# A change to a kernel

A Trainium2 kernel in raw Bass. Each change is traced through the code before it is run; then its result is given, and at the end why.

## The inputs

The reference program's inputs, by name, type and shape:

~~~text
x: float32 [2, 64, 1024]
ctx_4096: float32 [2, 1024, 1024]
L0_xattn_x1_scale: float32 [1]
L0_xattn_x1_zp: float32 [1]
L0_xattn_x2_scale: float32 [1]
L0_xattn_x2_zp: float32 [1]
L0_attn_in_proj_w: float32 [18560, 1024]
L0_attn_conv_w: float32 [10240, 1, 4]
L0_attn_conv_b: float32 [10240]
L0_attn_dt_bias: float32 [128]
L0_attn_A_log: float32 [128]
L0_attn_D: float32 [128]
L0_attn_norm_w: float32 [8192]
L0_attn_out_proj_w: float32 [1024, 8192]
L0_ffn_base_W: float32 [1024, 1024]
L0_ffn_router_W: float32 [8, 1024]
L0_ffn_lora_A: float32 [8, 1024, 16]
L0_ffn_lora_B: float32 [8, 16, 1024]
L1_xattn_W_lin1: float32 [128, 512]
L1_xattn_b_lin1: float32 [128]
L1_xattn_W_lin2: float32 [128, 512]
L1_xattn_b_lin2: float32 [128]
L1_xattn_W_conv1: float32 [64, 128]
L1_xattn_W_conv2: float32 [128, 128]
L1_xattn_W_conv3: float32 [64, 256]
L1_attn_weight: float32 [1024, 1024]
L1_attn_mask: int32 [1024, 1024]
L1_ffn_w12: float32 [2048, 1024]
L1_ffn_b12: float32 [2048]
L1_ffn_w3: float32 [1024, 1024]
L1_ffn_b3: float32 [1024]
~~~

## The kernel

This version passes the check below. Parts that the changes do not touch are left out, as marked.

~~~python
from contextlib import ExitStack
import concourse.bass as bass
from concourse import mybir
F32 = mybir.dt.float32
F16 = mybir.dt.float16
BF16 = mybir.dt.bfloat16
I32 = mybir.dt.int32
ALU = mybir.AluOpType
ACT = mybir.ActivationFunctionType
AX = mybir.AxisListType.X
P = 128
B, L, D = 2, 64, 1024
T = B * L
KC = D // P
HALF = 512
EPS = 1e-5
HOLD = 5
# ... lines 18 to 20 left out
NH, HD, NG, NS, CK = 128, 64, 8, 128, 4
DIN = NH * HD
GH = NH // NG
GB = DIN // NG // P
NBLK = DIN // P
NE, RANK = 8, 16
ER = NE * RANK
N = 1024
C = 64
NM = 4
WIN = 10
NHEAD = 4
CH = C // NHEAD
NT = N // P
# ... lines 35 to 42 left out
    def sem(self, name):
        return self.ctx.enter_context(self.nc.semaphore(name))
SPLIT_NORM = 3
class Norm:
    def __init__(self, k, nth):
        self.stat, self.std, self.turned, self.copied = k.norm_stat, k.norm_std, k.norm_turned, k.norm_copied
        self.stats = lambda count: 6 * nth + count
        self.stds = nth + 1
        self.turns = lambda count: 2 * nth - 2 + count
        self.copies = 2 * nth if nth < SPLIT_NORM else 2 * nth - 2
def norm_statistics(nc, k, n, half):
    nc.vector.bn_stats(k.bn[:, half, :], k.x[:, half * HALF:(half + 1) * HALF]).then_inc(n.stat, 1)
# ... lines 55 to 63 left out
def hold_clock(nc, k, bank, count):
    for _ in range(count):
        nc.tensor.matmul(k.ps[:, bank, 0:P], k.ident[:, :], k.ident[:, :], start=True, stop=True)
# ... lines 67 to 84 left out
def stage_quantised_product(nc, k, dr):
    CHUNKS, BUFS, KPC = 8, 8, 2
    with ExitStack() as ctx:
# ... lines 88 to 101 left out
        s_x, s_sc, s_co = k.sem("q_x_in"), k.sem("q_scales_in"), k.sem("q_coords_in")
# ... lines 103 to 113 left out
        def _(sp):
# ... lines 115 to 120 left out
            for c in range(CHUNKS):
                if c >= BUFS:
                    sp.wait_ge(s_q2, c - BUFS + 1)
                b, kc = c // (CHUNKS // B), c % (CHUNKS // B) * KPC
# ... lines 125 to 148 left out
        def _(v):
# ... lines 150 to 178 left out
            for c in range(CHUNKS):
                b, kc = c // (CHUNKS // B), c % (CHUNKS // B) * KPC
# ... lines 181 to 184 left out
                nc.vector.tensor_scalar(q2[:, b, kc:kc + KPC, :], buf, ROUND, ROUND + QMID, ALU.add, ALU.subtract).then_inc(s_q2, 1)
# ... lines 186 to 217 left out
        def _(pe):
# ... lines 219 to 223 left out
            for c in range(KC):
# ... lines 225 to 228 left out
            for c in range(CHUNKS):
                b, k0 = c // (CHUNKS // B), c % (CHUNKS // B) * KPC
                pe.wait_ge(s_q2, c + 1)
                for to, left in ((csum, lambda kc: onesz[:, b, :]), (acc, lambda kc: q1z[:, b, kc, :])):
                    for kc in range(k0, k0 + KPC):
                        first, last = b == 0 and kc == 0, b == B - 1 and kc == KC - 1
                        for h in range(2):
# ... lines 236 to 242 stand in the diff
class SortKeys:
    def __init__(self, nc, v, k, w, s_key, s_ext, s_allmax):
# ... lines 245 to 254 left out
        vec, w = self.nc.vector, self.w
# ... lines 256 to 258 left out
        vec, w, link = self.nc.vector, self.w, self.link
# ... lines 260 to 278 left out
        vec, link = self.nc.vector, self.link
# ... lines 280 to 292 left out
    def finish(self):
        vec, w, link = self.nc.vector, self.w, self.link
# ... lines 295 to 298 left out
        link(vec.scalar_tensor_tensor(out=t1, in0=X[2], scalar=1, in1=X[2], op0=SHR, op1=XOR))
# ... lines 300 to 310 left out
        key = w.key[:, :].rearrange("p (k g) -> p k g", k=2)
        link(vec.scalar_tensor_tensor(out=key, in0=axis(0), scalar=2, in1=axis(2), op0=SHL, op1=OR))
        link(vec.scalar_tensor_tensor(out=key, in0=axis(1), scalar=1, in1=key, op0=SHL, op1=OR))
        top_bit = 1 << (3 * BITS - 1)
        link(vec.tensor_scalar(w.spread[:, 0:NM * B * NT], w.key[:, :], top_bit, 1, AND, SHL))
        link(vec.scalar_tensor_tensor(out=self.k.keys[:, :].bitcast(I32), in0=w.key[:, :], scalar=top_bit,
                                      in1=w.spread[:, 0:NM * B * NT], op0=XOR, op1=OR))
        vec.transpose(w.rows[:, :], self.k.keys[:, :]).then_inc(self.s_key, 1)
# ... lines 319 to 321 left out
def stage_mixer(nc, k, dr):
    TP = L + CK - 1
    NPAR = CK + 3
    G0 = 5
    with ExitStack() as ctx:
        sb = lambda name, shape, dt=F32: k.sb(name, shape, dt, ctx)
        xpad = sb("xpad", [P, GB, B, TP])
        xc = sb("xc", [P, GB, T])
# ... lines 330 to 354 left out
        w.spread, w.key = sb("w_spread", [P, 192], I32), sb("w_key", [P, 64], I32)
        w.rows = sb("w_rows", [P, NM * B * NT])
        sem = lambda name: k.sem(f"m_{name}")
        s_par, s_const, s_const0 = sem("params_in"), sem("const"), sem("const0")
        s_proj, s_evac = sem("proj"), sem("evac")
# ... lines 360 to 365 left out
        s_rk, s_msum = sem("rank_step"), sem("mask_sum")
        s_rhs, s_seg, s_dec, s_M = sem("seg_rhs"), sem("seg"), sem("decay"), sem("M")
        s_xT, s_xs, s_Y, s_z = sem("x_turned"), sem("xs"), sem("Y"), sem("z")
        s_pg, s_y, s_ysq, s_yn = sem("parg"), sem("y"), sem("ysq"), sem("yn")
        s_sq = sem("ysq_sum")
        s_var, s_out, s_std, s_rs, s_xup = sem("var"), sem("out"), sem("group_std"), sem("group_rs"), sem("x_updated")
        n = Norm(k, 1)
        keyd = nc.dram_tensor("keys_scratch", [NM * B, N], F32).ap()
        ps = k.ps
        def chunk(j):
            return k.ring[:, 4 * j:4 * j + 4, :] if j < 4 else k.wt[:, 4 * j - 16:4 * j - 12, :]
        block = ctx.enter_context(nc.Block())
        @block.sync
        def _(sp):
# ... lines 380 to 382 left out
            def load_xg(g, q, first):
                if first:
                    sp.wait_ge(s_proj, q + 2)
                else:
                    sp.wait_ge(s_proj, 4 * g + 2 + q)
                blk = g * GB + 4 * (q % 2) + (NBLK if q < 2 else 0)
                src = dr["w_in"][bass.ds(blk, 4)] if not first else dr["w_in"][blk:blk + 4]
                sp.dma_start(chunk(q), src.rearrange("j p c -> p j c")).then_inc(k.ring_in[q], 16)
            def load_out(g, h, first):
                if first:
                    if h == 0:
                        sp.wait_ge(s_proj, 1)
                else:
                    sp.wait_ge(s_out, 2 * g - 1 + h)
                blk = g * GB + 4 * h
                src = dr["w_out"][blk:blk + 4] if first else dr["w_out"][bass.ds(blk, 4)]
                sp.dma_start(chunk(4 + h), src.rearrange("j p c -> p j c")).then_inc(k.ring_in[4 + h], 16)
# ... lines 400 to 405 left out
            for i in range(2):
                sp.dma_start(k.cloud.lin_n[:, i], dr[f"lin_n{i + 1}"]).then_inc(k.lin_in, 16)
                sp.dma_start(k.cloud.lin_c[:, i], dr[f"lin_c{i + 1}"]).then_inc(k.lin_in, 16)
                sp.dma_start(k.cloud.conv[:, i], dr[f"conv_t{i + 1}"]).then_inc(k.lin_in, 16)
                sp.dma_start(k.cloud.blin[:, i], dr[f"b_lin{i + 1}"]).then_inc(k.lin_in, 16)
            with sp.Fori(1, NG - 1) as g:
                for q in range(4):
                    load_xg(g + 1, q, False)
# ... lines 414 to 427 stand in the diff
                bank = q % 2
                for j in range(blocks):
                    for kc in range(KC):
                        mm = nc.tensor.matmul(ps[:, bank, j * T:(j + 1) * T], weights[:, j, kc * P:(kc + 1) * P],
                                              k.hT[:, kc, :], start=kc == 0, stop=kc == KC - 1)
                mm.then_inc(s_proj, 1)
            pe.wait_ge(k.ring_in[4], 16)
            project(k.wt, 0, 1)
            for j in range(4):
                if j >= 1:
                    pe.wait_ge(s_evac, j)
                pe.wait_ge(k.ring_in[j], 16)
                project(chunk(j), 1 + j, 4)
            pe.wait_ge(s_dt, 15)
            nc.tensor.transpose(ps[:, 2, 0:P], dtq[:, :], k.ident[:, :])
            nc.tensor.transpose(ps[:, 2, P:2 * P], dta[:, :], k.ident[:, :]).then_inc(s_dtt, 1)
# ... lines 444 to 460 stand in the diff
                    pe.wait_ge(s_dtc, 2)
                else:
# ... lines 463 to 467 left out
            def group(g, first, final=False):
                if not first:
                    segments(g, first)
                for q in range(4):
                    pe.wait_ge(s_evac, 4 * g + G0 + q - 1)
                    pe.wait_ge(k.ring_in[q], 16 * (g + 2))
# ... lines 474 to 501 left out
                for h in range(GH):
                    for b in range(B):
                        rows = slice(b * L, (b + 1) * L)
                        mm = nc.tensor.matmul(ps[h % 2 * HD:(h % 2 + 1) * HD, 4 + b, h // 2 * L:(h // 2 + 1) * L],
                                              xs[rows, h * HD:(h + 1) * HD], MT[rows, h, :], start=True, stop=True)
                mm.then_inc(s_Y, 1)
                if final:
                    out_projection(g - 1, 1, yn, None)
            pe.wait_ge(s_const, 9)
            group(0, True)
            with pe.Fori(1, NG - 1) as g:
# ... lines 513 to 519 stand in the diff
            norm_scalar(nc, act, k, n)
            norm_copy_scalar(nc, act, k, n)
            act.wait_ge(s_par, 48)
            nc.scalar.activation(ea[:, :], hp[:, 1:2], ACT.Exp).then_inc(s_dtr, 1)
            act.wait_ge(s_proj, 1)
# ... lines 525 to 528 left out
            def pad(bank, half):
# ... lines 530 to 533 left out
            def silu(dst, half, c):
                act.wait_ge(s_cv, 16 * c)
                nc.scalar.activation(dst, xc[:, 4 * half:4 * half + 4, :], ACT.Silu).then_inc(s_silu, 1)
            for j in range(4):
                act.wait_ge(s_proj, 2 + j)
# ... lines 539 to 545 left out
            def after_out(g):
                act.wait_ge(s_var, g + 1)
                nc.scalar.activation(gstd[:, :], ps[:, 4, 0:1], ACT.Sqrt, bias=k.eps[:, 0:1], scale=1.0 / (GB * P)).then_inc(s_std, 1)
# ... lines 549 to 554 left out
            def group(g, first, final=False):
                if not first:
                    decays(g, first)
                for h in range(2):
                    act.wait_ge(s_proj, 4 * g + G0 + h + 1)
# ... lines 560 to 563 left out
                for h in range(2):
                    act.wait_ge(s_proj, 4 * g + G0 + 2 + h + 1)
# ... lines 566 to 589 left out
        def _(v):
# ... lines 591 to 643 left out
            def rank(g):
# ... lines 645 to 661 left out
                vec.tensor_reduce(k.msum[:, bass.ds(g * 32, 32)], mchunk[:, :].rearrange("p (b c) -> p b c", c=32), AX,
# ... lines 663 to 666 left out
            def after_out(g, bank=6):
                v.wait_ge(s_rs, g + 1)
                v.wait_ge(s_out, 2 * g + 2)
                if not (isinstance(g, int) and g == 0):
# ... lines 671 to 676 stand in the diff
                if not first:
                    v.wait_ge(s_yn, 2 * g)
                vec.tensor_copy(parg[:, :, :].rearrange("p j c -> p (j c)"), par[:, bass.ds(g, 1), :].rearrange("p a c -> p (a c)")).then_inc(s_pg, 1)
                v.wait_ge(s_pg, g + 1)
                for h in range(2):
                    v.wait_ge(s_evac, 4 * g + G0 + h + 1)
# ... lines 683 to 717 left out
            with v.Fori(1, NG - 1) as g:
                group(g, False)
            group(NG - 1, False, True)
            rank(NG - 1)
            after_out(NG - 2)
# ... lines 723 to 731 stand in the diff
            gp.memset(tri_le[:, :], 1.0).then_inc(s_const0, 1)
            gp.memset(tri_gt[:, :], 0.0).then_inc(s_const0, 1)
# ... lines 734 to 737 left out
            gp.affine_select(out=tri_s[:, :], in_=tri_s[:, :], compare_op=ALU.is_gt, fill=0.0, base=0,
                             pattern=[[-1, P]], channel_multiplier=1).then_inc(s_const, 1)
            pool.wait_ge(s_const, 3)
            for b in range(B):
                rows, cols = slice(b * L, (b + 1) * L), slice(b * L, (b + 1) * L)
# ... lines 743 to 745 left out
                gp.memset(tri_gt[rows, cols], 1.0).then_inc(s_const, 1)
# ... lines 747 to 785 left out
            for q in range(4):
                pool.dma_start(bass.AP(tensor=keyd.tensor, offset=keyd.offset + q * row, ap=[[P, row], [row * P, 2], [1, row]]),
                               w.rows[q * row:(q + 1) * row, :].rearrange("c (a p) -> c a p", a=2)).then_inc(s_kd, 16)
# ... lines 789 to 799 left out
def stage_lora_experts(nc, k, dr):
    SCALING = 2.0
    with ExitStack() as ctx:
        sb = lambda name, shape, dt=F32: k.sb(name, shape, dt, ctx)
        prob, nmax, esum, ersum = sb("prob", [P, NE]), sb("nmax", [P, 1]), sb("esum", [P, 1]), sb("ersum", [P, 1])
        gt, eq, before = sb("gt", [P, NE, NE]), sb("eq", [P, NE, NE]), sb("before", [P, NE, NE])
        place, wsel = sb("place", [P, NE]), sb("wsel", [P, NE])
        mid, midT = sb("mid", [P, ER]), sb("midT", [P, T])
        sem = lambda name: k.sem(f"e_{name}")
        s_c, s_lr, s_base, s_exp, s_r = sem("const"), sem("logits"), sem("base"), sem("exp"), sem("route")
        s_mt, s_mc, s_out, s_x = sem("mid_turned"), sem("mid_copied"), sem("out"), sem("x")
        n = Norm(k, 2)
        ps = k.ps
        lar = k.ring[:, 8:10, :].rearrange("p a c -> p (a c)")[:, 0:KC * (ER + NE)].rearrange("p (k e) -> p k e", k=KC)
        block = ctx.enter_context(nc.Block())
        @block.sync
        def _(sp):
            sp.dma_start(k.wt[:, :, :], dr["wt"]).then_inc(k.wt_in, 16)
        @block.tensor
        def _(pe):
            hold_clock(nc, k, 7, HOLD)
            norm_tensor(nc, pe, k, n)
            pe.wait_ge(n.copied, n.copies)
            pe.wait_ge(k.moe_in, 48)
# ... lines 824 to 839 stand in the diff
            norm_copy_scalar(nc, act, k, n)
            act.wait_ge(s_r, 1)
            nc.scalar.activation(prob[:, :], ps[:, 2, ER:ER + NE], ACT.Exp, bias=nmax[:, 0:1], accum_out=esum[:, 0:1]).then_inc(s_exp, 1)
            act.wait_ge(s_mt, 1)
            nc.scalar.copy(midT[:, :], ps[:, 5, 0:P]).then_inc(s_mc, 1)
            load_root(nc, k)
        @block.vector
        def _(v):
# ... lines 848 to 880 left out
            for c in range(2):
                cols = slice(c * HALF, (c + 1) * HALF)
                v.wait_ge(s_out, c + 1)
# ... lines 884 to 892 left out
def stage_sparse_linear_and_ffn(nc, k, dr, out):
    MB = D // P
    with ExitStack() as ctx:
# ... lines 896 to 900 left out
        sem = lambda name: k.sem(f"f_{name}")
        s_w12 = [sem(f"w12_in{i}") for i in range(4)]
        s_b, s_c = sem("bias_in"), sem("const")
        s_sp, s_x, s_up, s_gate, s_x4, s_out, s_fin, s_store = (sem(i) for i in ("sparse", "x", "up", "gate", "x4", "out", "fin", "stored"))
        n5, n6 = Norm(k, 4), Norm(k, 5)
        ps = k.ps
        block = ctx.enter_context(nc.Block())
        @block.sync
        def _(sp):
            sp.dma_start(b12[:, :], dr["b12"]).then_inc(s_b, 16)
            sp.dma_start(b3[:, :], dr["L1_ffn_b3"].rearrange("(a d) -> a d", a=1)).then_inc(s_b, 16)
            for i in range(4):
                for half in range(2):
                    blk = half * MB + 2 * i
# ... lines 915 to 990 left out
STEP, TRIO = 24, 3
STEPS = -(-N // STEP)
LEAD = WIN // 2
# ... lines 994 to 1000 left out
PERMS = 10
PRODUCTS = NM * B * NT
# ... lines 1003 to 1007 left out
PARTS_AND_WEIGHTS = 2 + B + 1 + 5 + B
# ... lines 1009 to 1022 left out
        self.conv_d, self.blocks = k.sb("conv3_diagonal", [P, 2, P], F32), k.sb("blocks", [P, P], F32)
        self.f16 = k.sb("f16", [P, N + STEP], F16)
        self.WC = [k.sb("WC1", [P, 3, P], BF16), k.sb("WC2", [P, 2, P], BF16)]
        self.lin_n, self.lin_c = k.sb("lin_n", [P, 2, 2, P], F32), k.sb("lin_c", [P, 2, NM, P], F32)
        self.conv, self.blin = k.sb("conv_t", [P, 2, P], F32), k.sb("b_lin", [P, 2, 1], F32)
        self.filled, self.shaped = k.sem("c_filled"), k.sem("c_shaped")
def cloud_constants(nc, pool, k, c):
# ... lines 1030 to 1034 left out
    gp.iota(c.iota[:, :], [[1, N]], base=0, channel_multiplier=0, allow_small_or_imprecise_dtypes=True).then_inc(c.filled, 1)
    pool.wait_ge(c.filled, 12)
    for q in range(4):
        gp.memset(c.blocks[32 * q:32 * q + 32, 32 * q:32 * q + 32], 1.0).then_inc(c.filled, 1)
    pool.wait_ge(c.filled, 16)
    made = 0
    for r in range(2):
        half = slice(r * C, (r + 1) * C)
        for m, cnt, value in ((c.rows_u[half, :].rearrange("p (s i) -> p s i", i=32), 4, 1.0), (c.cols_v[half, :, :], SLOTS, FAR)):
            gp.affine_select(out=m, in_=m, compare_op=ALU.is_ge, fill=0.0, base=0, pattern=[[0, cnt], [1, m.shape[2]]],
                             channel_multiplier=-WIN).then_inc(c.shaped, 1)
            pool.wait_ge(c.shaped, made + 1)
            gp.affine_select(out=m, in_=m, compare_op=ALU.is_ge, fill=0.0, base=WIN - 1, pattern=[[0, cnt], [-1, m.shape[2]]],
                             channel_multiplier=WIN).then_inc(c.shaped, 1)
            pool.wait_ge(c.shaped, made + 2)
            gp.affine_select(out=m, in_=m, compare_op=ALU.is_ge, fill=value, base=30, pattern=[[0, cnt], [0, m.shape[2]]],
                             channel_multiplier=-1).then_inc(c.shaped, 1)
            pool.wait_ge(c.shaped, made + 3)
            gp.affine_select(out=m, in_=m, compare_op=ALU.is_ge, fill=0.0, base=31, pattern=[[0, cnt], [0, m.shape[2]]],
# ... lines 1054 to 1059 stand in the diff
        made = k.cloud
        self.iota, self.X, self.PP, self.rows_u, self.cols_v = made.iota, made.X, made.PP, made.rows_u, made.cols_v
        self.conv_d, self.blocks, self.f16, self.WC = made.conv_d, made.blocks, made.f16, made.WC
        slots = lambda first, count: k.ring[:, first:first + count, :].rearrange("p a n -> p (a n)")
        self.perm = k.perm
# ... lines 1065 to 1067 left out
        self.W = N + WIN - 1 - LEAD
        self.fsT = sb("sortedT", [P, 4, self.W])
        self.pre = sb("first_windows", [P, 4, LEAD, WIN])
        self.fTr = k.ring[:, 0:4, :]
# ... lines 1072 to 1076 left out
        self.XR = [x.rearrange("p (s d) -> p s d", s=SLOTS) for x in (slots(7 + u // 2, 1).bitcast(F16)[:, u % 2 * N:(u % 2 + 1) * N] for u in range(PHASES))]
        self.OT = [sb(f"OT{u}", [P, 2, B, COLS]) for u in range(2)]
# ... lines 1079 to 1085 stand in the diff
        self.f1, self.f2 = k.ring[:, 4, :], k.ring[:, 5:7, :]
        self.lin_n, self.lin_c, self.conv, self.blin = made.lin_n, made.lin_c, made.conv, made.blin
        self.conv_2, self.flag = sb("conv3_last", [P, C]), sb("block_flags", [P, KC * 32])
# ... lines 1089 to 1091 left out
def stage_cloud_layer(nc, k, dr, c, layer):
    O = C * layer
    nb = 1 if layer == 1 else B
    with ExitStack() as ctx:
        sem = lambda name: k.sem(f"c{layer}_{name}")
# ... lines 1097 to 1105 stand in the diff
        turned_order = [(half, a) for half in range(2) for a in range(2)]
        (s_X, s_S, s_max, s_sub, s_E, s_den, s_P, s_hi, s_lo, s_turned, s_xt, s_XR, s_PV, s_O, s_H, s_red) = c.step_sems
        t0 = STEPS * (layer - 1)
        s_PT = c.placed
        def placed(it, ph):
# ... lines 1111 to 1119 stand in the diff
        turns = n.turns if n else lambda count: count
        WC = c.WC[layer - 1]
        src = k.h if layer == 1 else c.f1
        ps = k.ps
        xt = [ps[:, bank, :].bitcast(F16) for bank in XT_BANK]
        block = ctx.enter_context(nc.Block())
        def walk(eng, body):
            for it in range(FIRST):
                body(it, lambda lag, it=it: (it - lag, (it - lag) % PHASES))
            with eng.Fori(FIRST // PHASES, (STEPS - LAST) // PHASES) as four:
# ... lines 1130 to 1134 left out
        draining = lambda it: isinstance(it, int) and it >= STEPS - LAST
        after = lambda it, lag: not isinstance(it, int) or it >= lag
        @block.sync
        def _(sp):
# ... lines 1139 to 1141 left out
            if layer == 1:
                sp.dma_start(c.conv_2[:, :], dr["conv3_last"]).then_inc(c.conv3_in, 16)
                for b in range(B):
                    rows = slice(b * C, (b + 1) * C)
                    sp.dma_start(c.conv_d[rows, :, rows], dr["conv3_diag"]).then_inc(c.conv3_in, 16)
            if layer == 1:
                sp.wait_ge(n.stat, n.stats(6))
            for a in range(2):
                for b in range(B):
                    for r in range(2):
                        for m in range(NM):
                            at, to = b * C + (a * 2 + r) * CH, r * C + m * CH
                            sp.dma_start(c.fTr[to:to + CH, a * B + b, :], src[at:at + CH, :]).then_inc(s_cc, 16)
            if layer == 2:
                sp.wait_ge(s_f16, f160 + 2)
                for to in range(2):
                    for b in range(B):
                        sp.dma_start(c.both[to * C:(to + 1) * C, b, :], c.f16[b * C:(b + 1) * C, :]).then_inc(s_both, 16)
            def place(it, ph):
# ... lines 1161 to 1163 left out
                sp.wait_ge(s_turned, t0 + it + 1)
                if draining(it):
                    sp.wait_ge(s_PV, t0 + it - 1)
                for q in range(4):
                    quad = slice(32 * q, 32 * q + 32)
                    sp.dma_start(c.PT[u][quad, q], c.PC[u][quad]).then_inc(s_PT[u], 16)
            walk(sp, lambda it, lagged: place(*lagged(0)))
# ... lines 1171 to 1187 stand in the diff
                for i in halves:
                    for j in range(4):
                        mm = nc.tensor.transpose(ps[:, i, j * P:(j + 1) * P], src[:, (4 * i + j) * P:(4 * i + j + 1) * P], k.ident[:, :])
                    mm.then_inc(s_turn, 1)
            hold_clock(nc, k, 5, 2 * HOLD)
            for i, (b, m) in enumerate(order):
                if i >= 2:
                    pe.wait_ge(s_row, row0 + i - 1)
                for at in range(NT):
                    j = i * NT + at
                    t = sort_order(layer, j)[2]
                    if i == 0 and at in (0, NT // 2):
                        pe.wait_ge(s_wc, wc0 + (1 if at == 0 else 2))
                    if j >= PERMS:
                        pe.wait_ge(s_perm, perm0 + j - PERMS + 1)
# ... lines 1203 to 1207 left out
                    mm.then_inc(s_ord, 1)
                if i % NM == NM - 1:
                    pe.wait_ge(s_row, row0 + i + 1)
                    for n_turned, (half, a) in enumerate(turned_order):
                        g = i // NM * 4 + n_turned
                        if g >= 2:
                            pe.wait_ge(s_sc, sc0 + g - 1)
                        for j in range(4):
                            mm = nc.tensor.transpose(ps[:, 2 + g % 2, j * P:(j + 1) * P], c.fsg[:, 4 * half + j, a * P:(a + 1) * P], k.ident[:, :])
                        mm.then_inc(s_st, 1)
            pe.wait_ge(s_wc, wc0 + PARTS_AND_WEIGHTS)
            if layer == 1:
                pe.wait_ge(s_f16, f160 + 2)
            else:
                pe.wait_ge(s_both, 16 * 2 * B)
            def scores(it, ph):
                if not inside(it):
                    return
                pe.wait_ge(s_X, t0 + it + 1)
                if after(it, 1):
                    pe.wait_ge(s_sub, t0 + it)
# ... lines 1229 to 1242 left out
            def rows(it, ph):
# ... lines 1244 to 1253 left out
            def weighted_rows(it, ph):
# ... lines 1255 to 1257 left out
                pe.wait_ge(s_XR, t0 + it + 1)
                if after(it, 1):
                    pe.wait_ge(s_O, t0 + it)
# ... lines 1261 to 1269 left out
            def linear(it, ph):
                if not inside(it):
                    return
                if after(it, 2):
                    pe.wait_ge(s_red, t0 + it - 1)
                pe.wait_ge(s_O, t0 + it + 1)
# ... lines 1276 to 1290 left out
            def step(it, lagged):
                scores(*lagged(0))
                rows(*lagged(0))
                if isinstance(it, int) and 1 <= it < LINEAR_LAG:
                    hold_clock(nc, k, H_BANK + 1, 2 * HOLD)
# ... lines 1296 to 1298 left out
            if layer == 2:
                pe.wait_ge(c.conv3_in, 16 * (1 + B))
                pe.wait_ge(s_sub, t0 + STEPS)
                for half in range(2):
                    cols = slice(half * HALF, (half + 1) * HALF)
                    nc.tensor.matmul(ps[:, half, :], c.conv_d[:, 0, :], k.h[:, cols], start=True, stop=False)
# ... lines 1305 to 1310 stand in the diff
            sc = nc.scalar
            if layer == 1:
                norm_scalar(nc, act, k, n)
            for made, half in enumerate(halves):
                act.wait_ge(s_turn, turns(made + 1))
                sc.mul(c.spl[:, 0, 4 * half:4 * half + 4, :], ps[:, half, :].rearrange("p (c t) -> p c t", t=P), SCALE).then_inc(s_spl, 1)
            if n:
                act.wait_ge(n.stat, n.stats(6))
            sc.copy(c.f16[:, 0:N], src[:, :]).then_inc(s_f16, 1)
            sc.copy(c.f16[:, N:N + LEAD], src[:, 0:LEAD]).then_inc(s_f16, 1)
            for i, (b, m) in enumerate(order):
                act.wait_ge(s_ord, ord0 + NT * (i + 1))
                if i == NM:
                    act.wait_ge(s_st, st0 + 4)
                sc.mul(fcopy(c.fsg[:, :, m * CH:], [[2 * P, NT], [C, NHEAD], [1, CH]]),
                       ps[:, (i + halves[0]) % 2, :].rearrange("p (t h c) -> p t h c", t=NT, h=NHEAD), 1 / SCALE).then_inc(s_row, 1)
                if i % NM == NM - 1:
                    for n_turned, (half, a) in enumerate(turned_order):
                        g = i // NM * 4 + n_turned
                        act.wait_ge(s_st, st0 + g + 1)
                        sc.copy(c.fsT[:, a * B + b, half * HALF:(half + 1) * HALF], ps[:, 2 + g % 2, :]).then_inc(s_sc, 1)
            def unload(it, ph):
                if not inside(it):
                    return
                act.wait_ge(s_PV, t0 + it + 1)
                if after(it, 2):
                    act.wait_ge(s_H, t0 + it - 1)
                sc.copy(c.OT[ph % 2][:, :, :, :].rearrange("p a b n -> p a (b n)"), ps[:, O_BANK:O_BANK + 2, 0:2 * COLS]).then_inc(s_O, 1)
            def copy_rows(it, ph):
                if not inside(it):
                    return
                act.wait_ge(s_xt, t0 + it + 1)
                sc.copy(c.XR[ph][:, :, :].rearrange("p s d -> p (s d)"), xt[ph % 2]).then_inc(s_XR, 1)
            def high_part(it, ph):
                if not inside(it):
                    return
                act.wait_ge(s_P, t0 + it + 1)
                if after(it, 2):
                    act.wait_ge(s_turned, t0 + it - 1)
                sc.copy(c.PP[ph % 2][:, :, 0:ROWS, 0], c.S[ph % 2][:, :, :]).then_inc(s_hi, 1)
            def exponentials(it, ph):
                if not inside(it):
                    return
                act.wait_ge(s_sub, t0 + it + 1)
                S = c.S[ph % 2][:, :, :].rearrange("p s i -> p (s i)")
                sc.activation(S, S, ACT.Exp, scale=float((NM * CH) ** -0.5)).then_inc(s_E, 1)
# ... lines 1357 to 1362 left out
            for b in range(nb):
                act.wait_ge(s_end, nb)
                sc.activation(c.stdb[:, b:b + 1], c.mvb[:, b, 1:2], ACT.Sqrt, bias=k.eps[:, 0:1]).then_inc(s_std, 1)
        @block.vector
        def _(v):
            vec = nc.vector
            if layer == 1:
                norm_vector(nc, v, k, n)
            def second_part(at, whole, first, made):
# ... lines 1372 to 1378 stand in the diff
                vec.tensor_copy(c.cb[:, :], ps[:, 6, 3 * P:3 * P + 1]).then_inc(s_wc, 1)
                rest = ps[:, 6, 2 * O:3 * O]
                for s in range(3):
                    if s:
                        v.wait_ge(s_wc, wc0 + 2 + B + 2 * s)
                        vec.tensor_tensor(c.wrest[:, 0:O], rest, c.wparts[:, s - 1, 0:O], ALU.subtract).then_inc(s_wc, 1)
                        rest = c.wrest[:, 0:O]
                        v.wait_ge(s_wc, wc0 + 3 + B + 2 * s)
                    vec.tensor_copy(c.wparts[:, s, 0:O], rest).then_inc(s_wc, 1)
                v.wait_ge(s_wc, wc0 + 2 + B + 1 + 5)
                for b in range(B):
                    rows = slice(b * C, (b + 1) * C)
                    if layer == 1:
                        vec.tensor_copy(WC[rows, :, b * C:(b + 1) * C], c.wparts[rows, :, 0:O]).then_inc(s_wc, 1)
                    else:
                        vec.tensor_copy(WC[rows, 0:2 - b, :], c.wparts[rows, b:3:2, 0:O]).then_inc(s_wc, 1)
            for made, half in enumerate(halves):
                second_part(c.spl[:, 1, 4 * half:4 * half + 4, :], ps[:, half, :].rearrange("p (c t) -> p c t", t=P),
                            c.spl[:, 0, 4 * half:4 * half + 4, :], made + 1)
            for j in range(PERMS, PRODUCTS):
                v.wait_ge(s_ord, ord0 + j - PERMS + 1)
                at = rank_column(layer, j)
                vec.tensor_scalar(c.perm[:, perm_buffer(layer, j), :], c.iota[:, :], k.rank[:, at:at + 1], None, ALU.is_equal).then_inc(s_perm, 1)
# ... lines 1402 to 1408 stand in the diff
                row = c.W
                ends = lambda at, dims: fcopy(c.fsT[:, 0, at:], [[row, 4]] + dims)
                vec.tensor_copy(c.fsT[:, :, N:row], ends(N - 1, [[0, row - N]])).then_inc(s_fs, 1)
                for i in range(LEAD):
                    vec.tensor_copy(c.pre[:, :, i, 0:i + LEAD + 1], c.fsT[:, :, 0:i + LEAD + 1]).then_inc(s_fs, 1)
                    if i < LEAD - 1:
                        vec.tensor_copy(c.pre[:, :, i, i + LEAD + 1:WIN], ends(i + LEAD, [[0, WIN - i - LEAD - 1]])).then_inc(s_fs, 1)
            def reduce(it, ph):
                if not inside(it):
                    return
                v.wait_ge(s_H, t0 + it + 1)
                last = isinstance(it, int) and it == STEPS - 1
                cols = LASTN * WIN if last else COLS
                raw = c.f1[:, None, :] if layer == 1 else c.f2[:, :, :]
# ... lines 1423 to 1432 left out
                ins.then_inc(s_red, 1)
            def shift(it, ph):
# ... lines 1435 to 1438 left out
                v.wait_ge(s_S, t0 + it + 1)
                if after(it, 2):
                    v.wait_ge(s_lo, t0 + it - 1)
                scores = ps[:, S_BANK:S_BANK + 2, 0:COLS].rearrange("p r (s i) -> p r s i", i=ROWS)
                vec.tensor_reduce(c.mx[u][:, :].rearrange("p (r s) -> p r s", r=2), scores, AX, ALU.max).then_inc(s_max, 1)
                v.wait_ge(s_max, t0 + it + 1)
                vec.tensor_tensor(S[:, :, :].rearrange("p (r s) i -> p r s i", r=2), scores,
                                  fcopy(c.mx[u][:, :], [[SLOTS, 2], [1, SLOTS], [0, ROWS]]), ALU.subtract).then_inc(s_sub, 1)
            words = lambda x: x[:, :, :, :].rearrange("p s j w -> p (s j w)").bitcast(F32)
            def turn(it, ph):
                if not inside(it):
                    return
                v.wait_ge(s_lo, t0 + it + 1)
                if draining(it):
                    v.wait_ge(s_PT[ph % 2], placed(it - 2, ph))
                elif after(it, 2):
                    v.wait_ge(s_PV, t0 + it - 1)
                vec.transpose(words(c.PC[ph % 2]), words(c.PP[ph % 2])).then_inc(s_turned, 1)
            def denominators(it, ph):
# ... lines 1458 to 1460 left out
                v.wait_ge(s_E, t0 + it + 1)
                vec.tensor_reduce(c.den[u][:, :], c.S[u][:, :, :], AX, ALU.add).then_inc(s_den, 1)
                v.wait_ge(s_den, 2 * t0 + it * 2 + 1)
                vec.reciprocal(c.den[u][:, :], c.den[u][:, :]).then_inc(s_den, 1)
            def step(it, lagged):
                reduce(*lagged(REDUCE_LAG))
                shift(*lagged(0))
# ... lines 1468 to 1472 left out
            v.wait_ge(s_red, t0 + STEPS)
            for b in range(nb):
                vec.bn_aggr(c.mvb[:, b, :], c.stats[:, b, :, :].rearrange("p s w -> p (s w)")).then_inc(s_end, 1)
            v.wait_ge(s_end, nb)
            vec.tensor_scalar(c.shift[:, 0:nb], c.mvb[:, 0:nb, 0], c.cb[:, 0:1], c.cb[:, 0:1], ALU.add, ALU.subtract).then_inc(s_end, 1)
# ... lines 1478 to 1490 stand in the diff
            if layer == 1:
                pool.wait_ge(s_zero, 32)
            pool.wait_ge(s_cc, cc0 + 16 * B * NHEAD * NM)
            def first_differences():
                for landed, a, count, b in ((4, 0, 2, batches[0]), (5, 0, 1, batches[1]), (6, 1, 1, batches[1])):
                    pool.wait_ge(s_sc, sc0 + landed)
                    ab = a * B + b
                    ins = gp.tensor_tensor(fcopy(c.X[0][:, ab, :], [[B * STEP // TRIO * 32, count], [32, STEP // TRIO], [WIN, TRIO], [1, WIN]]),
                                           fcopy(c.fsT[:, ab, :], [[B * c.W, count], [TRIO, STEP // TRIO], [1, TRIO], [1, WIN]]),
                                           fcopy(c.fTr[:, ab, LEAD:], [[B * N, count], [TRIO, STEP // TRIO], [1, TRIO], [0, WIN]]), ALU.subtract)
                ins.then_inc(s_X, 1)
            def differences(it, ph):
# ... lines 1503 to 1505 left out
                if after(it, 2):
                    pool.wait_ge(s_xt, t0 + it - 1)
# ... lines 1508 to 1510 left out
                if isinstance(it, int) and it == 2:
                    pool.wait_ge(s_sc, sc0 + 8)
                if last:
                    pool.wait_ge(s_fs, fs0 + 2 * LEAD)
# ... lines 1515 to 1526 left out
            def normalise(it, ph):
# ... lines 1528 to 1530 left out
                pool.wait_ge(s_den, 2 * t0 + it * 2 + 2)
                gp.tensor_tensor(S, S, fcopy(c.den[ph % 2][:, :], [[1, 2 * SLOTS], [0, ROWS]]), ALU.mult).then_inc(s_P, 1)
            def low_part(it, ph):
# ... lines 1534 to 1536 left out
                pool.wait_ge(s_hi, t0 + it + 1)
                gp.tensor_tensor(PP[:, :, 0:ROWS, 1], c.S[ph % 2][:, :, :], PP[:, :, 0:ROWS, 0], ALU.subtract).then_inc(s_lo, 1)
# ... lines 1539 to 1549 left out
def stage_cloud_output(nc, k, dr, c):
    with ExitStack() as ctx:
# ... lines 1552 to 1554 left out
        sem = lambda name: k.sem(f"o_{name}")
        s_h, s_st, s_std, s_x = (sem(i) for i in ("h", "stat", "std", "x"))
        ps = k.ps
# ... lines 1558 to 1599 left out
def host_layout(inp, np):
# ... lines 1601 to 1607 left out
    conv = np.concatenate([a["L0_attn_conv_w"][:, 0, :], a["L0_attn_conv_b"][:, None]], axis=1)
# ... lines 1609 to 1624 left out
    for layer, perm in ((1, (2, 0, 3, 1)), (2, (1, 3, 0, 2))):
# ... lines 1626 to 1635 left out
def build(nc, dr, out):
    with ExitStack() as ctx:
# ... lines 1638 to 1640 left out
        k.hT = k.sb("hT", [P, KC, T], F32)
# ... lines 1642 to 1651 left out
        k.keys = k.sb("keys", [P, NM * B * NT], F32)
        k.rank = k.sb("rank", [P, NM * B * NT], F32)
        k.msum = k.sb("msum", [P, KC * 32], F32)
        k.ring_in = [k.sem(f"ring_in{i}") for i in range(6)]
        k.norm_stat, k.norm_std, k.norm_turned, k.norm_copied = (k.sem(f"norm_{i}") for i in ("stat", "std", "turned", "copied"))
# ... lines 1657 to 1662 stand in the diff
        k.perm = k.ring[:, 16 - PERMS // 2:16, :].rearrange("p a n -> p (a n)").bitcast(F16).rearrange("p (u n) -> p u n", n=N)
        stage_quantised_product(nc, k, dr)
# ... lines 1665 to 1674 left out
    dr = {n: nc.dram_tensor(f"in_{n}", a.shape, mybir.dt.from_np(a.dtype), kind="ExternalInput").ap() for n, a in arrays.items()}
# ... lines 1676 to 1679 left out
~~~

## The check

Each version is built for the chip and then run in the instruction-level simulator with its race detector on. The run must end, and the outputs must be finite and agree with the reference within bounds. A version can fail by a data race, a semaphore race, a deadlock, NaN or inf, wrong values, a read of memory that it has not written, or a refusal by the build. The simulator fills memory that was never written with NaN and refuses most reads of bytes that still belong to an earlier tile.

## Change 1, to the kernel above

~~~diff
--- before.py
+++ after.py
@@ -236,7 +236,7 @@
                             mm = nc.tensor.matmul(to(h), left(kc), q2[:, b, kc, h * HALF:(h + 1) * HALF], start=first, stop=last)
                     if c == CHUNKS - 1:
                         mm.then_inc(s_mm, 1)
-            hold_clock(nc, k, 0, 8 * HOLD)
+            hold_clock(nc, k, 0, 2 * HOLD)
 KEY_STEPS = 10 + 7 + (BITS - 1) * (3 * 3 + 2 * 4) + 2 + 8 + 8 + 2 + 2 + 1
 SHL, SAR, SHR = ALU.logical_shift_left, ALU.arith_shift_right, ALU.logical_shift_right
 AND, OR, XOR = ALU.bitwise_and, ALU.bitwise_or, ALU.bitwise_xor
@@ -414,14 +414,17 @@
                 for h in range(2):
                     load_out(g, h, False)
             for h in range(2):
-                load_out(NG - 1, h, False)
-            sp.wait_ge(s_proj, G0 + 4 * NG)
+                sp.wait_ge(s_proj, G0 + 4 * (NG - 1) + 3 + h)
+                blk = (NG - 1) * GB + 4 * h
+                sp.dma_start(chunk(2 + h), dr["w_out"][blk:blk + 4].rearrange("j p c -> p j c")).then_inc(k.ring_in[4 + h], 16)
             sp.wait_ge(s_mch, 16 * NG)
             sp.dma_start(k.ring[:, 0:KC, :], dr["base_w"]).then_inc(k.moe_in, 16)
+            sp.wait_ge(s_out, 2 * NG - 1)
             sp.dma_start(k.ring[:, 8:10, :].rearrange("p a c -> p (a c)")[:, 0:KC * (ER + NE)], dr["lora_a_router"]).then_inc(k.moe_in, 16)
             sp.dma_start(k.ring[:, 10, :], dr["lora_b"]).then_inc(k.moe_in, 16)
         @block.tensor
         def _(pe):
+            hold_clock(nc, k, 0, 4 * HOLD)
             norm_tensor(nc, pe, k, n)
             pe.wait_ge(n.copied, n.copies)
             def project(weights, q, blocks):
@@ -444,17 +447,21 @@
             def variance(g):
                 pe.wait_ge(s_sq, 3 * g + 3)
                 nc.tensor.matmul(ps[:, 4, 0:1], ysq[:, 0, :], ones[:, :], start=True, stop=True).then_inc(s_var, 1)
-            def out_projection(g, h, rows, before_h1=variance, bank=6):
+            def out_projection(g, h, rows, before_h1=variance, bank=6, weights=k.wt):
                 if h == 0 and bank == 6:
                     pe.wait_ge(s_xup, 2 * g)
                 pe.wait_ge(s_yn, 2 * g + h + 1)
                 if h and before_h1:
                     before_h1(g)
                 pe.wait_ge(k.ring_in[4 + h], 16 * (g + 2 - h))
-                for j in range(4 * h, 4 * h + 4):
-                    for c in range(2):
-                        mm = nc.tensor.matmul(ps[:, bank + c, :], rows[:, j, :], k.wt[:, j, c * HALF:(c + 1) * HALF],
-                                              start=j == 0, stop=j == GB - 1)
+                parts = [(j, c) for j in range(4 * h, 4 * h + 4) for c in range(2)]
+                if bank == 0 and h:
+                    parts.sort(key=lambda x: x[1])
+                for j, c in parts:
+                    mm = nc.tensor.matmul(ps[:, bank + c, :], rows[:, j, :], weights[:, j, c * HALF:(c + 1) * HALF],
+                                          start=j == 0, stop=j == GB - 1)
+                    if bank == 0 and j == GB - 1 and c == 0:
+                        mm.then_inc(s_out, 1)
                 mm.then_inc(s_out, 1)
             def segments(g, first):
                 if first:
@@ -513,7 +520,7 @@
                 group(g, False)
             group(NG - 1, False, True)
             for h in range(2):
-                out_projection(NG - 1, h, xc, bank=0)
+                out_projection(NG - 1, h, xc, bank=0, weights=k.ring[:, 8:16, :])
             hold_clock(nc, k, 2, 2 * HOLD)
         @block.scalar
         def _(act):
@@ -671,6 +678,10 @@
                     v.wait_ge(s_xup, 2 * g)
                 for c in range(2):
                     cols = slice(c * HALF, (c + 1) * HALF)
+                    if bank == 0 and c:
+                        v.wait_ge(s_xup, 2 * g + 1)
+                        norm_statistics(nc, k, Norm(k, 2), 0)
+                        v.wait_ge(s_out, 2 * g + 3)
                     vec.scalar_tensor_tensor(out=k.x[:, cols], in0=ps[:, bank + c, :], scalar=grs[:, 0:1], in1=k.x[:, cols],
                                              op0=ALU.mult, op1=ALU.add).then_inc(s_xup, 1)
             def group(g, first, final=False):
@@ -723,9 +734,8 @@
             v.wait_ge(s_xup, 2 * (NG - 1))
             inverse(NG - 1)
             after_out(NG - 1, 0)
-            for half in range(2):
-                v.wait_ge(s_xup, 2 * NG - 1 + half)
-                norm_statistics(nc, k, Norm(k, 2), half)
+            v.wait_ge(s_xup, 2 * NG)
+            norm_statistics(nc, k, Norm(k, 2), 1)
         @block.gpsimd
         def _(pool):
             gp = nc.gpsimd
@@ -824,16 +834,24 @@
             for kc in range(KC):
                 mm = nc.tensor.matmul(ps[:, 2, 0:ER + NE], k.hT[:, kc, :], lar[:, kc, :], start=kc == 0, stop=kc == KC - 1)
             mm.then_inc(s_lr, 1)
-            for c in range(2):
-                for kc in range(KC):
-                    mm = nc.tensor.matmul(ps[:, 3 + c, :], k.hT[:, kc, :], k.ring[:, kc, c * HALF:(c + 1) * HALF],
-                                          start=kc == 0, stop=False)
+            def base(c, chunks):
+                for kc in chunks:
+                    nc.tensor.matmul(ps[:, 3 + c, :], k.hT[:, kc, :], k.ring[:, kc, c * HALF:(c + 1) * HALF],
+                                     start=kc == 0, stop=False)
+            def adapters(c):
+                nc.tensor.matmul(ps[:, 3 + c, :], midT[:, :], k.ring[:, 10, c * HALF:(c + 1) * HALF], start=False, stop=True).then_inc(s_out, 1)
+            base(0, range(KC))
+            base(1, range(0, 3))
             pe.wait_ge(s_r, 12)
             nc.tensor.transpose(ps[:, 5, 0:P], mid[:, :], k.ident[:, :]).then_inc(s_mt, 1)
+            base(1, range(3, 5))
             pe.wait_ge(s_mc, 1)
-            for c in range(2):
-                nc.tensor.matmul(ps[:, 3 + c, :], midT[:, :], k.ring[:, 10, c * HALF:(c + 1) * HALF], start=False, stop=True).then_inc(s_out, 1)
-            hold_clock(nc, k, 7, 2 * HOLD)
+            adapters(0)
+            base(1, range(5, KC))
+            adapters(1)
+            weight_products(nc, pe, k, 1)
+            nc.tensor.matmul(ps[:, 7, 0:KC * 32], k.cloud.blocks[:, :], k.msum[:, :], start=True, stop=True).then_inc(k.block_sums, 1)
+            hold_clock(nc, k, 2, HOLD)
         @block.scalar
         def _(act):
             norm_scalar(nc, act, k, n)
@@ -1054,6 +1072,15 @@
                              channel_multiplier=-1).then_inc(c.shaped, 1)
             made += 4
     pool.wait_ge(c.shaped, made)
+def weight_products(nc, pe, k, layer):
+    O = C * layer
+    pe.wait_ge(k.lin_in, 128)
+    lin_n, lin_c, conv, blin = (x[:, layer - 1] for x in (k.cloud.lin_n, k.cloud.lin_c, k.cloud.conv, k.cloud.blin))
+    for a in range(2):
+        nc.tensor.matmul(k.ps[:, 6, a * O:(a + 1) * O], lin_n[:, a, :], conv[:, 0:O], start=True, stop=True)
+    for m in range(NM):
+        nc.tensor.matmul(k.ps[:, 6, 2 * O:3 * O], lin_c[:, m, :], conv[:, 0:O], start=m == 0, stop=m == NM - 1)
+    nc.tensor.matmul(k.ps[:, 6, 3 * P:3 * P + 1], conv[:, :], blin[:, :], start=True, stop=True).then_inc(k.weights_made, 1)
 class Cloud:
     def __init__(self, k, ctx):
         sb = lambda name, shape, dt=F32: k.sb(name, shape, dt, ctx)
@@ -1079,7 +1106,7 @@
         self.step_sems = [k.sem(f"c_{i}") for i in ("X", "scores", "max", "shifted", "exp", "den", "P", "P_high", "P_low", "P_turned",
                                                     "X_turned", "X_rows", "PV", "O", "H", "reduced")]
         self.placed = [k.sem(f"c_P_placed{u}") for u in range(2)]
-        self.order_sems = [k.sem(f"c_{i}") for i in ("split", "f16", "weight_products", "parts_and_weights", "centre_copied", "perm",
+        self.order_sems = [k.sem(f"c_{i}") for i in ("split", "f16", "parts_and_weights", "centre_copied", "perm",
                                                      "ordered", "rows", "sorted_turned", "sorted_copied", "windows")]
         self.stats = sb("stats", [P, B, STEPS, 6])
         self.mvb, self.stdb, self.rsb, self.shift, self.cb = sb("mvb", [P, B, 2]), sb("stdb", [P, B]), sb("rsb", [P, B]), sb("shift", [P, B]), sb("cb", [P, 1])
@@ -1097,9 +1124,9 @@
         if layer == 1:
             s_zero = sem("placed_zeros")
         s_turn = k.norm_turned if layer == 1 else sem("turned")
-        s_spl, s_f16, s_wp, s_wc, s_cc, s_perm, s_ord, s_row, s_st, s_sc, s_fs = c.order_sems
-        spl0, f160, wp0, wc0, cc0, perm0, ord0, row0, st0, sc0, fs0 = ((layer - 1) * i for i in (
-            2, 2, 1, PARTS_AND_WEIGHTS, 16 * B * NHEAD * NM, PRODUCTS - PERMS, PRODUCTS, B * NM, 8, 8, 2 * LEAD))
+        s_spl, s_f16, s_wc, s_cc, s_perm, s_ord, s_row, s_st, s_sc, s_fs = c.order_sems
+        spl0, f160, wc0, cc0, perm0, ord0, row0, st0, sc0, fs0 = ((layer - 1) * i for i in (
+            2, 2, PARTS_AND_WEIGHTS, 16 * B * NHEAD * NM, PRODUCTS - PERMS, PRODUCTS, B * NM, 8, 8, 2 * LEAD))
         order = [sort_order(layer, j)[:2] for j in range(0, PRODUCTS, NT)]
         halves = (0, 1) if layer == 1 else (1, 0)
         batches = (order[0][0], order[-1][0])
@@ -1111,9 +1138,7 @@
             before = (layer - 1) * (STEPS - STEPS // 2 if ph % 2 == 0 else STEPS // 2)
             return it * 32 + 64 * before + (64 if ph % 2 == 0 else 32)
         s_end, s_std = sem("end"), sem("std")
-        if layer == 1:
-            s_sum = sem("block_sums")
-        else:
+        if layer == 2:
             s_both = sem("f16_both")
             s_early = sem("early_products")
         n = Norm(k, 3) if layer == 1 else None
@@ -1171,17 +1196,6 @@
         @block.tensor
         def _(pe):
             hold_clock(nc, k, 5, HOLD)
-            def weight_products():
-                pe.wait_ge(k.lin_in, 128)
-                lin_n, lin_c, conv, blin = (x[:, layer - 1] for x in (c.lin_n, c.lin_c, c.conv, c.blin))
-                for a in range(2):
-                    nc.tensor.matmul(ps[:, 6, a * O:(a + 1) * O], lin_n[:, a, :], conv[:, 0:O], start=True, stop=True)
-                for m in range(NM):
-                    nc.tensor.matmul(ps[:, 6, 2 * O:3 * O], lin_c[:, m, :], conv[:, 0:O], start=m == 0, stop=m == NM - 1)
-                nc.tensor.matmul(ps[:, 6, 3 * P:3 * P + 1], conv[:, :], blin[:, :], start=True, stop=True).then_inc(s_wp, 1)
-                if layer == 1:
-                    nc.tensor.matmul(ps[:, 7, 0:KC * 32], c.blocks[:, :], k.msum[:, :], start=True, stop=True).then_inc(s_sum, 1)
-            weight_products()
             if layer == 1:
                 norm_tensor(nc, pe, k, n)
             else:
@@ -1305,6 +1319,9 @@
                     mm = nc.tensor.matmul(ps[:, half, :], c.conv_d[:, 1, :], c.f1[:, cols], start=False, stop=False)
                 mm.then_inc(s_early, 1)
                 pe.wait_ge(s_early, 1)
+            else:
+                pe.wait_ge(s_red, t0 + STEPS)
+                weight_products(nc, pe, k, 2)
             hold_clock(nc, k, 4, 2 * HOLD)
         @block.scalar
         def _(act):
@@ -1372,7 +1389,7 @@
                 v.wait_ge(s_spl, spl0 + made)
                 vec.scalar_tensor_tensor(out=at, in0=whole, scalar=SCALE, in1=first, op0=ALU.mult, op1=ALU.subtract).then_inc(s_wc, 1)
             def weights():
-                v.wait_ge(s_wp, wp0 + 1)
+                v.wait_ge(k.weights_made, layer)
                 for b in range(B):
                     at = b * C if layer == 1 else 0
                     vec.tensor_copy(c.WN[:, :, b, at:at + O], ps[:, 6, 0:2 * O].rearrange("p (a o) -> p a o", a=2)).then_inc(s_wc, 1)
@@ -1402,7 +1419,7 @@
                 if j == 3 * NT:
                     weights()
                 if layer == 1 and j == 4 * NT:
-                    v.wait_ge(s_sum, 1)
+                    v.wait_ge(k.block_sums, 1)
                     vec.tensor_scalar(c.flag[:, :], ps[:, 7, 0:KC * 32], 0.0, None, ALU.is_gt)
             def edges():
                 v.wait_ge(s_sc, sc0 + 8)
@@ -1478,13 +1495,14 @@
             v.wait_ge(s_std, nb)
             vec.reciprocal(c.rsb[:, 0:nb], c.stdb[:, 0:nb]).then_inc(s_end, 1)
             v.wait_ge(s_end, nb + 2)
-            raws = [c.f1[:, :] if layer == 1 else c.f2[:, b, :] for b in range(nb)]
-            for b in range(nb):
-                vec.tensor_scalar(raws[b], raws[b], c.shift[:, b:b + 1], c.rsb[:, b:b + 1], ALU.subtract, ALU.mult).then_inc(s_end, 1)
-            for b in range(nb):
-                v.wait_ge(s_end, nb + 3 + b)
-                vec.scalar_tensor_tensor(out=raws[b], in0=raws[b], scalar=0.2, in1=raws[b], op0=ALU.mult, op1=ALU.max).then_inc(s_end, 1)
-            v.wait_ge(s_end, 3 * nb + 2)
+            raw = c.f1[:, None, :] if layer == 1 else c.f2[:, :, :]
+            pieces = [(half, b) for half in ((1, 0) if layer == 1 else (0, 1)) for b in range(nb)]
+            for i, (half, b) in enumerate(pieces):
+                piece = raw[:, b, half * HALF:(half + 1) * HALF]
+                vec.tensor_scalar(piece, piece, c.shift[:, b:b + 1], c.rsb[:, b:b + 1], ALU.subtract, ALU.mult).then_inc(s_end, 1)
+                v.wait_ge(s_end, nb + 2 + 2 * i + 1)
+                vec.scalar_tensor_tensor(out=piece, in0=piece, scalar=0.2, in1=piece, op0=ALU.mult, op1=ALU.max).then_inc(s_end, 1)
+            v.wait_ge(s_end, nb + 2 + 2 * len(pieces))
         @block.gpsimd
         def _(pool):
             gp = nc.gpsimd
@@ -1657,6 +1675,7 @@
         k.moe_in = k.sem("moe_in")
         k.coord_ready = k.sem("coord_ready")
         k.ps = ctx.enter_context(nc.psum_tensor("ps", [P, 8, HALF], F32))
+        k.weights_made, k.block_sums = k.sem("weights_made"), k.sem("block_sums")
         k.lin_in, k.wt_in, k.w3_in = k.sem("lin_in"), k.sem("wt_in"), k.sem("w3_in")
         k.cloud = CloudConstants(k)
         k.ring, k.wt = k.sb("ring", [P, 16, D], F32), k.sb("wt", [P, KC, D], F32)
~~~

### Trace

1. Hunks in diff order.
 - Quantised stage: the last `hold_clock` drops from 40 to 10 matmuls, bank 0.
 - Mixer SP: the last `w_out` halves go to `chunk(2 + h)` (ring slots 8–15), gated by `s_proj` instead of `s_out`; a new `s_out` wait precedes the lora loads. Mixer PE gains 20 clock-holding matmuls in bank 0.
 - `out_projection`: a `weights` argument, a sort by column half for bank 0, h=1, and one more `s_out` increment.
 - `after_out`: for bank 0, `bn_stats` of half 0 sits between the halves, with a wait on `s_out` 2g+3. The tail does half 1 only.
 - Lora PE: base products reordered, `weight_products` and block sums appended (banks 6, 7), the hold moved to bank 2.
 - Cloud: `weight_products` becomes global; `s_wp` and `s_sum` become `k.weights_made` and `k.block_sums`; layer 2's products run at the end of layer 1.
 - Cloud tail: normalisation in half-row pieces on `s_end`.

2. Clock holds. The 20 matmuls in bank 0 read `k.ident`, which the earlier stage's hold already reads. Bank 0 is next written by TensorE through `project`, with `start=kc == 0`. The Trainium skill's PSUM page says matmuls start and complete in program order, so these writes do not overtake each other.

3. Are ring slots 8–15 free for the last `w_out`? NG=8, G0=5, GB=8. Project counts are 1, then 2..5, then group g's q gives 4g+6+q, as `load_xg` confirms by waiting 4g+2+q for group g over group g−1. Group 7: q=2 gives 36, q=3 gives 37. The new wait is `G0 + 4 * (NG - 1) + 3 + h` = 36, 37. Chunk 2 and chunk 3 are therefore consumed. The removed wait for 37 is met by h=1, so `base_w` into slots 0–7 stays guarded.

4. Weights index. `weights=k.ring[:, 8:16, :]`, j=0..7 reads slot 8+j: h=0 slots 8–11, h=1 slots 12–15, matching chunks 2 and 3. The lora loads write slots 8–10 (j=0..2), read in h=0. `s_out` reaches 15 after h=0 of g=7, and the new wait is 2·8−1=15. Closed.

5. `s_out` counts. Groups 0–6 give 14; g=7 h=0 gives 15; in h=1 the sorted parts are (4..7, 0), (4..7, 1). (7,0) increments to 16, (7,1) to 17, each instruction once. `after_out(7, 0)` waits 16 and reads bank 0, then waits `s_xup` 15, takes statistics of `k.x` half 0, waits `s_out` 17 and reads bank 1. While bank 0 is read, PE does not write it. The tail waits `s_xup` 16. Every number agrees.

6. Semaphore counts on `ring_in[4]` and `ring_in[5]`. `ring_in[4]`: initial load 16, `load_out(0..6, 0)` up to 128, last load 144; g=7 h=0 wants 16·9=144. `ring_in[5]`: `load_out(0..6, 1)` up to 112, last load 128; g=7 h=1 wants 16·8=128. Totals are right.

7. Can the last load's increments meet an earlier wait on the same semaphore? Before the change, `load_out(7, 1)` waited `s_out` 2·7−1+1=14, which is `out_projection(6, 1)` finished, hence PE had already passed its wait for 112. Now the load waits only for `s_proj` 37, the q=3 projection of group 7. In `group(7, False, True)` the q loop comes first; after the Y matmuls stands `if final: out_projection(g - 1, 1, yn, None)`, which is g=6, h=1, whose wait is `ring_in[5]` ≥ 16·(6+2−1)=112.

8. Follow that by hand. SP issues `load_out(6, 1)` into wt when `s_out` ≥ 12; it takes `ring_in[5]` from 96 to 112. SP never waits for its arrival. On `s_proj` 37 it issues the last load on the same semaphore, taking it from 112 to 128. PE reaches its wait for 112 only after the projection that released the second load. Nothing printed makes the first load's completion precede the second's issue: the `s_out` 12 gate is the previous group's product, and `s_proj` 37 depends on `ring_in[0..3]`.

9. Does the queue order close it? The Trainium skill's DMA page says completion is not FIFO per issuing engine, and that with two DMAs in flight on one semaphore a wait can be met by the later DMA's early engine completions before the earlier one has fully landed. So 112 could be, for example, 8 increments of load 7 and 8 of load 8, with part of wt slots 4–7 still stale. The destinations differ, so the data writes do not collide; the semaphore wait is what becomes ambiguous.

10. The same question for `ring_in[4]`: the last load is released at `s_proj` 36, while PE's wait for 128 is in `out_projection(6, 0)`. Its call lies in left-out lines 474–501, so its place relative to q=2 cannot be settled. The `ring_in[5]` case does not need it.

11. Lora PE. Bank 4 opens with kc=0 and runs 0–2, 3–4, 5–7, then `adapters(1)`; bank 3 is complete before `adapters(0)`. The transpose uses bank 5, so no zero region is shared. `weight_products` waits `lin_in` 128, and the mixer issues 2·4 loads of 16 = 128. `k.msum` is written in the mixer. `k.cloud.blocks` comes from `cloud_constants`, whose call site is left out; were it in this stage's Pool block, no printed wait would order it.

12. Cloud semaphores. `order_sems` now has 10 names, 10 unpacked values, 10 offsets. `weights()` waits `k.weights_made` ≥ layer: 1 from lora, 2 from layer 1's tail. That tail waits `s_red` ≥ STEPS, downstream of the last step's PSUM readers. Layer 2 previously wrote bank 6 at its start, so its survival until `weights()` is unchanged.

13. Cloud tail. nb=2: `s_end` is 4 at the loop; piece i makes 5+2i, waited as nb+2+2i+1 = 5+2i, then the max makes 6+2i. Four pieces end at 12 = nb+2+2·4. For nb=1: 3, then 4..7, end 7. Pieces cover both halves.

14. Weighing. Buffers, banks and counts elsewhere agree. The strongest finding is step 8: dropping the `s_out` gate leaves two loads in flight on `ring_in[5]` while a wait for the first one's total is pending, an ordering fault that a race detector can report whatever the timing. Less settled are `ring_in[4]` and the site of `cloud_constants`. The forecast is a semaphore race, with some doubt whether the detector treats loads of one queue as ordered.

Verdict before the run: it fails with a semaphore race (chance of passing: 36 in 100).

### Result

The version failed with a semaphore race.

~~~text
SemaphoreRace: PE (I-1232) waits for semaphore $104 ring_in4 >= 128, which can be met by SP (I-411) (incremented it to 128) and also by SP (I-423) (incremented it to 144): on hardware the wait may pass after either.
~~~

## Trying a fix

Step 8 found this fault on `ring_in[5]`; the message names its h=0 twin, left open in step 10: `ring_in4`, group 6's 128 against the last load's 144. Both last loads need semaphores whose pending waits their `s_proj` gates follow: `ring_in[2]` and `ring_in[3]`, keeping the early issue.

~~~diff
--- before.py
+++ after.py
@@ -417,5 +417,5 @@
                 sp.wait_ge(s_proj, G0 + 4 * (NG - 1) + 3 + h)
                 blk = (NG - 1) * GB + 4 * h
-                sp.dma_start(chunk(2 + h), dr["w_out"][blk:blk + 4].rearrange("j p c -> p j c")).then_inc(k.ring_in[4 + h], 16)
+                sp.dma_start(chunk(2 + h), dr["w_out"][blk:blk + 4].rearrange("j p c -> p j c")).then_inc(k.ring_in[2 + h], 16)
             sp.wait_ge(s_mch, 16 * NG)
             sp.dma_start(k.ring[:, 0:KC, :], dr["base_w"]).then_inc(k.moe_in, 16)
@@ -454,5 +454,8 @@
                 if h and before_h1:
                     before_h1(g)
-                pe.wait_ge(k.ring_in[4 + h], 16 * (g + 2 - h))
+                if bank == 0:
+                    pe.wait_ge(k.ring_in[2 + h], 16 * (g + 3))
+                else:
+                    pe.wait_ge(k.ring_in[4 + h], 16 * (g + 2 - h))
                 parts = [(j, c) for j in range(4 * h, 4 * h + 4) for c in range(2)]
                 if bank == 0 and h:
~~~

Group 7 waits for 144 on `ring_in[2]` and `ring_in[3]` before the projections that raise `s_proj` to 36 and 37. The last loads follow those waits and bring both semaphores to 160, which is 16 * (7 + 3). On `ring_in[4]` and `ring_in[5]` the totals end at 128 and 112. A left-out later use of these counts, or a hidden fault around the moved weight products, remains possible; a pass is still likelier. Chance of passing: 80 in 100.

The patched version passed the check.

The run confirms that the race is gone and that the passing run needed no further repair; the patched version was not run on a chip. The patch cures the fault: each last load now follows the pending wait on its own semaphore, and the early `s_proj` gates stay. By the same rule, restoring waits for `s_out` 13 and 14 would also mend it, but would hold each load behind group 6's product; that was not run. The `ring_in[5]` half was not tested alone.

## Why change 1 failed

A wait for a count is safe from an increment that it did not count if that increment is ordered after the wait, or after the increments that the wait counted. Before the change, the `s_out` waits in `load_out` gave the first order; the waits for `s_proj` 36 and 37 give neither.

The Trainium skill's DMA page reports early completions filling an earlier count on trn2, with partitions still stale. A chip could therefore multiply by stale `k.wt`; that timing is not run.

The trace in hindsight. The forecast was right. Steps 7 to 9 decided it: the lost `s_out` gate, then 112 fillable by two loads.

One clause of step 2 very probably does not hold: it says that bank 0 is next written through `project`, but `norm_tensor(nc, pe, k, n)` stands between the new hold and `project`. Its body is left out, yet cloud layer 1 reads what it turned from `ps[:, half, :]` with halves 0 and 1, so it likely writes bank 0 first. That is TensorE work in the same queue, so the step's conclusion stands.

Step 10 left its half open because the call of `out_projection(6, 0)` is left out; the result shows that this wait is not ordered before the last load's increment. The `ring_in[5]` half was not reported; the patched version moves both halves. Step 11's doubt about `cloud_constants` rested on left-out lines; the patched version leaves that call unchanged, and it passed.

To carry over. When a load is issued earlier by swapping the wait before it, check whether the old wait also ordered the load's increment after the consumer's wait for the previous count on the same semaphore, or after the increments which that wait counts. If the load's increment stays on that semaphore and the consumer still waits for the previous count, one of these two orders must still hold; new destination bytes do not replace it.
